# A change to a kernel

A Trainium2 kernel in raw Bass. Each change is traced through the code before it is run; then its result is given, and at the end why.

## The inputs

From the reference program:

~~~python
kernel_name = 'mk_xattn_ffn_d4_seqx_r8_a59b2f'
~~~

The reference program's inputs, by name, type and shape:

~~~text
x: float32 [32, 128, 128]
ctx_1024: float32 [32, 128, 128]
L0_xattn_Wg: float32 [128, 8]
L0_xattn_bg: float32 [8]
L0_xattn_W1: float32 [8, 128, 512]
L0_xattn_b1: float32 [8, 512]
L0_xattn_W2: float32 [8, 512, 128]
L0_xattn_b2: float32 [8, 128]
L0_ffn_centroids: float32 [8, 128]
L0_ffn_routing_bias: float32 [8]
L0_ffn_Wfc_r: float32 [8, 512, 128]
L0_ffn_Wproj_r: float32 [8, 128, 512]
L0_ffn_Wfc_sh: float32 [2, 512, 128]
L0_ffn_Wproj_sh: float32 [2, 128, 512]
L1_xattn_Wq: float32 [128, 128]
L1_xattn_bq: float32 [128]
L1_xattn_Wk: float32 [128, 128]
L1_xattn_bk: float32 [128]
L1_xattn_Wv: float32 [128, 128]
L1_xattn_bv: float32 [128]
L1_xattn_Wo: float32 [128, 128]
L1_xattn_bo: float32 [128]
L1_ffn_gate_w: float32 [8, 128]
L1_ffn_fc1_w: float32 [8, 512, 128]
L1_ffn_fc1_b: float32 [8, 1, 512]
L1_ffn_fc2_w: float32 [8, 512, 128]
L1_ffn_fc2_b: float32 [8, 1, 128]
L2_xattn_w_concat: float32 [128, 128]
L2_ffn_weight: float32 [128, 128]
L2_ffn_bias: float32 [128]
L3_xattn_Wq: float32 [16, 128, 8]
L3_xattn_Wk: float32 [16, 128, 8]
L3_xattn_Wv: float32 [16, 128, 8]
L3_xattn_Wo: float32 [128, 128]
L3_ffn_router_w: float32 [32, 128]
L3_ffn_router_bias: float32 [32]
L3_ffn_gate_w: float32 [32, 128, 128]
L3_ffn_up_w: float32 [32, 128, 128]
L3_ffn_down_w: float32 [32, 128, 128]
L3_ffn_sgate_w: float32 [512, 128]
L3_ffn_sup_w: float32 [512, 128]
L3_ffn_sdown_w: float32 [128, 512]
~~~

## The kernel

This version passes the check below. Parts that the changes do not touch are left out, as marked.

~~~python
from contextlib import ExitStack
import numpy as np
import concourse.bass as bass
from concourse import mybir
F32 = mybir.dt.float32
F32R = mybir.dt.float32r
BF16 = mybir.dt.bfloat16
F16 = mybir.dt.float16
FP8 = mybir.dt.float8e4
U32 = mybir.dt.uint32
I32 = mybir.dt.int32
ALU = mybir.AluOpType
# ... lines 13 to 15 left out
TILES = 32
N = TILES * D
CH = 512
CHUNKS = N // CH
# ... lines 20 to 33 left out
        self.sem, self.base, self.per, self.slots = sem, base, per, slots
        self.credit = per * slots
    def done(self, i):
        return i * self.per + (self.base + self.per * (1 + self.slots))
    def free(self, i):
        return i * self.per + (self.base + self.per)
class Chain:
    def __init__(self, sem):
        self.sem, self.count = sem, 0
# ... lines 43 to 50 left out
    def sb(self, name, shape, dt=F32, ctx=None):
        return (ctx or self.ctx).enter_context(self.nc.sbuf_tensor(name, shape, dt))
    def ps(self, name, ctx, shape=(128, CH), dt=F32):
        return ctx.enter_context(self.nc.psum_tensor(name, list(shape), dt))
    def counter(self, name, items, per=1, slots=2):
        if name not in self.counters:
            self.counters[name] = [self.ctx.enter_context(self.nc.semaphore(f"s_{name}")), 0]
        sem, base = self.counters[name]
        self.counters[name][1] += (items + slots) * per
        return Counter(sem, base, per, slots)
# ... lines 61 to 66 left out
def mm3(pe, out, ah, al, bh, bl, start=True, stop=True):
    pe.matmul(out, ah, bh, start=start, stop=False)
    pe.matmul(out, ah, bl, start=False, stop=False)
    return pe.matmul(out, al, bh, start=False, stop=stop)
def spread(ap, n):
    return ap.unsqueeze(2).to_broadcast([ap.shape[0], ap.shape[1], n])
def setup_phase(k, x, ctxT, router_w, router_b, logits):
    nc = k.nc
    with ExitStack() as here:
# ... lines 76 to 81 left out
        high = k.counter("high", CHUNKS)
        low = k.counter("low", CHUNKS)
        scored = k.counter("scored", CHUNKS)
        kept = k.counter("kept", CHUNKS)
# ... lines 86 to 123 left out
        def _(dve):
# ... lines 125 to 127 left out
            with dve.Fori(0, PAIRS) as it:
                for u in range(2):
# ... lines 130 to 137 left out
                    dve.tensor_tensor(
                        logits[:, cols(c, TPC * 8)].rearrange("p (t e) -> p t e", e=8),
                        ps[u][:, :TPC * 8].rearrange("p (t e) -> p t e", e=8),
                        br[:].unsqueeze(1).to_broadcast([128, TPC, 8]), ALU.add).then_inc(kept.sem, 1)
        @block.tensor
        def _(pe):
            pe.nop().then_inc(scored.sem, scored.credit)
            pe.wait_ge(loaded.sem, loaded.done(1))
            with pe.Fori(0, PAIRS) as it:
                for u in range(2):
                    c = it * 2 + u
                    pe.wait_ge(arrived[u].sem, arrived[u].done(it))
                    pe.wait_ge(kept.sem, kept.free(c))
# ... lines 151 to 166 left out
def norm_phase(k, name, add_y=False, routed=0, add_xn=False, router=None, quant=None, rows=False, columns=True):
    nc = k.nc
    turns = bool(columns or router or quant)
    with ExitStack() as here:
# ... lines 171 to 197 left out
        high = k.counter("high", CHUNKS * bool(columns or quant))
        low = k.counter("low", CHUNKS * bool(columns or quant))
        scored = k.counter("scored", CHUNKS * bool(router or quant))
        kept = k.counter("kept", CHUNKS * bool(router or quant))
# ... lines 202 to 211 left out
        if quant:
# ... lines 213 to 215 left out
            step = k.sb(f"{name}_step", [D, D], F32, here)
# ... lines 217 to 249 left out
        def _(act):
# ... lines 251 to 253 left out
            if add_y:
                with act.Fori(0, PAIRS) as it:
                    for u in range(2):
# ... lines 257 to 259 left out
                        act.activation(ystage[:, u], k.Y[:, cols(c)], ACT.Copy).then_inc(staged.sem, 1)
# ... lines 261 to 264 left out
            with act.Fori(0, PAIRS) as it:
                for u in range(2):
                    c = it * 2 + u
                    act.wait_ge(turned.sem, turned.done(c))
                    if columns or quant:
                        act.wait_ge(low.sem, low.free(c))
                    if router:
                        act.wait_ge(scored.sem, scored.free(c))
                    act.activation(xs[:, u], psb[u][:], ACT.Copy).then_inc(taken.sem, 1)
                    if columns and not quant:
                        act.sem_inc(k.passed, 1)
                        act.activation(k.xn[:, 0, cols(c)], psb[u][:], ACT.Copy).then_inc(high.sem, 1)
                if quant:
                    for u in range(2):
                        c = it * 2 + u
                        act.wait_ge(scored.sem, scored.done(c))
                        act.wait_ge(kept.sem, kept.free(c))
                        act.activation(o16[:, u], psl[u][:], ACT.Copy).then_inc(rounded.sem, 1)
        @block.tensor
        def _(pe):
            for s in (returned, turned, scored):
                pe.nop().then_inc(s.sem, s.credit)
            if turns:
# ... lines 288 to 300 left out
                for i2 in range(PAIRS // 2):
                    for w in range(2):
# ... lines 303 to 310 left out
                        for u in range(2):
                            c = i2 * 4 + (2 * w + u)
                            if router:
                                pe.wait_ge(taken.sem, taken.done(c))
                                pe.wait_ge(kept.sem, kept.free(c))
# ... lines 316 to 319 left out
                            if quant:
                                pe.wait_ge(low.sem, low.done(c))
# ... lines 322 to 334 left out
        def _(dve):
# ... lines 336 to 340 left out
            if quant:
# ... lines 342 to 346 left out
                dve.tensor_tensor(wq[:], wf[:], step[:], ALU.subtract).then_inc(wquant.sem, 1)
# ... lines 348 to 390 left out
            def split(w):
                chunks = [(u, 2 * w + u) for u in range(2)]
                for u, c in chunks:
                    if columns or quant:
                        dve.wait_ge(taken.sem, taken.done(c))
                    if quant:
                        dve.tensor_copy(x8[:, u], xs[:, u], saturate=False).then_inc(high.sem, 1)
                        dve.wait_ge(high.sem, high.done(c))
                        dve.wait_ge(scored.sem, scored.free(c))
                        dve.tensor_copy(x16[:, u], x8[:, u]).then_inc(low.sem, 1)
                    elif columns:
                        dve.wait_ge(high.sem, high.done(c))
                        dve.tensor_tensor(k.xn[:, 1, cols(c)], xs[:, u], k.xn[:, 0, cols(c)].bitcast(F32),
                                                  ALU.subtract).then_inc(low.sem, 1)
                if quant:
                    for u, c in chunks:
                        dve.wait_ge(rounded.sem, rounded.done(c))
                        dve.tensor_scalar(k.Y[:, cols(c)], o16[:, u], bq[:], None, ALU.add).then_inc(kept.sem, 1)
                if router:
                    for u, c in chunks:
                        dve.wait_ge(scored.sem, scored.done(c))
                        out = logits[:, cols(c, TPC * E)]
                        if br_dram is None:
                            dve.tensor_copy(out, psl[u][:, :TPC * E]).then_inc(kept.sem, 1)
                        else:
                            dve.tensor_tensor(out.rearrange("p (t e) -> p t e", e=E),
                                                       psl[u][:, :TPC * E].rearrange("p (t e) -> p t e", e=E),
                                                       br[:].unsqueeze(1).to_broadcast([128, TPC, E]), ALU.add) \
                                                           .then_inc(kept.sem, 1)
# ... lines 420 to 463 left out
def route_phase(k, name, E, top, logits, rule, blocks, size=CH, bias=None, cap=None):
    nc = k.nc
    W = TILES * E
    L = TILES * (top if cap else 1)
    PARTS = N // size
    with ExitStack() as here:
# ... lines 470 to 476 left out
        before = k.sb(f"{name}_before", [128, 128], BF16, here)
# ... lines 478 to 482 left out
        steps = k.sb(f"{name}_steps", [128, PARTS], F32, here)
# ... lines 484 to 511 left out
        if bias is not None:
            @block.sync
            def _(sp):
                sp.nop().then_inc(loaded.sem, loaded.credit)
                sp.dma_start(br[:], bias.partition_broadcast(128)).then_inc(loaded.sem, 16)
# ... lines 517 to 553 left out
        def _(pe):
# ... lines 555 to 558 left out
            for b in range(banks):
                lo, hi = b * per, min(E, b * per + per)
                if cap is not None:
# ... lines 562 to 568 left out
        def _(dve):
            for s in (shifted, masks_ready):
                dve.nop().then_inc(s.sem, s.credit)
            if bias is not None:
# ... lines 573 to 578 left out
            elif rule == "softmax":
                link(dve, dve.tensor_reduce(red[:], v3(logits[:]), AX.X, ALU.max))
                dve.tensor_tensor(v3(eq[:]), v3(logits[:]), spread(red[:], E), ALU.subtract).then_inc(shifted.sem, 1)
# ... lines 582 to 599 left out
            if cap is not None:
# ... lines 601 to 612 left out
            if rule != "softmax":
                last = rule == "sigmoid"
                link(dve, dve.tensor_reduce(red[:], tops[:].rearrange("p j t -> p t j"), AX.X, ALU.max))
                dve.tensor_tensor(tops[:], tops[:], red[:].unsqueeze(1).to_broadcast([128, top, TILES]),
                                  ALU.subtract).then_inc(shifted.sem, 1)
# ... lines 618 to 624 left out
            for b in range(banks):
                part = slice(b * CH, min(E * L, b * CH + CH))
                n = part.stop - part.start
                link(dve, dve.tensor_tensor_scan(cum[:, part], chain_mask[:, part], ps_all[b][:, :n], 0.0,
                                                 ALU.mult, ALU.add))
                link(dve, dve.tensor_tensor(row[:, part], cum[:, part], ps_all[b][:, :n], ALU.subtract))
                link(dve, dve.tensor_tensor(row[:, part], row[:, part], ps_in[b][:, :n], ALU.add))
            by_e = row[:].rearrange("p (e l) -> p e l", l=L)
            total = cum[:].rearrange("p (e l) -> p e l", l=L)[:, :, L - 1]
            if cap is None:
                more = over[:, :E * PARTS].rearrange("p (e s) -> p e s", s=PARTS)
                link(dve, dve.tensor_tensor(more, spread(total, PARTS),
                                            steps[:].unsqueeze(1).to_broadcast([128, E, PARTS]), ALU.is_gt))
                link(dve, dve.tensor_reduce(nblk[:], more, AX.X, ALU.add))
                link(dve, dve.tensor_tensor_scan(upto[:], ones[:, :E], nblk[:], 0.0, ALU.mult, ALU.add))
                link(dve, dve.tensor_tensor(nblk[:], upto[:], nblk[:], ALU.subtract))
# ... lines 641 to 647 left out
            if cap is not None:
# ... lines 649 to 651 left out
            for j in range(top):
                if cap is not None:
                    mine = row[:].rearrange("p (e j t) -> p j t e", j=top, t=TILES)[:, j]
                    link(dve, dve.tensor_tensor(v3(eq[:]), v3(picks[:, j]), valid[:, j], ALU.mult))
                    link(dve, dve.tensor_reduce(ok[:, j], v3(eq[:]), AX.X, ALU.add))
                else:
                    mine = row[:].rearrange("p (e t) -> p t e", t=TILES)
                link(dve, dve.tensor_tensor(v3(eq[:]), v3(picks[:, j]), mine, ALU.mult))
                link(dve, dve.tensor_reduce(at[:, j], v3(eq[:]), AX.X, ALU.add))
            if cap is not None:
                link(dve, dve.tensor_tensor(k.gates[:, :top], k.gates[:, :top], ok[:], ALU.mult))
                link(dve, dve.tensor_tensor(at[:], at[:], spare[:], ALU.subtract))
# ... lines 664 to 673 left out
            link(dve, dve.tensor_tensor(begun, begun, past, ALU.subtract))
# ... lines 675 to 679 left out
def moe_phase(k, name, kind, E, top, blocks, w_dram, bias=None, shared=0, fixed=0):
    nc = k.nc
    FT = 4
    WC = 2 * FT * D
    UP = FT * D
    HB = 2 * CH
    func = {"relu": ACT.Relu, "gelu": ACT.Gelu}[kind]
    pre = CHUNKS * shared
    steps = pre + blocks
# ... lines 689 to 706 stand in the diff
        work = k.sb(f"{name}_work", [128, 3, TPC], F32, here)
        b1 = k.sb(f"{name}_b1", [128, 4, FT], F32, here) if bias else None
        b2 = k.sb(f"{name}_b2", [128, 4, 1], F32, here) if bias else None
        pst = k.ps(f"{name}_pst", here)
        psu = [k.ps(f"{name}_psu{u}", here, (128, HB)) for u in range(2)]
        psy = [k.ps(f"{name}_psy{u}", here) for u in range(2)]
        psz = k.ps(f"{name}_psz", here)
        per = 16 * (3 if bias else 1)
        sent = k.counter("rows_sent", TILES * top, 16, slots=0)
        w_in = [k.counter(f"w_in{v}", -(-(loads - v) // RAW), per, slots=1) for v in range(RAW)]
        x_in = [k.counter(f"x_in{v}", -(-(blocks - v) // ROWS_IN), 16, slots=1) for v in range(ROWS_IN)]
        y_out = [k.counter(f"y_out{v}", -(-(blocks - v) // 2), 16 * TPC, slots=0) for v in range(2)]
# ... lines 719 to 734 stand in the diff
        zout = k.counter("y_kept", outs, slots=1)
        block = here.enter_context(nc.Block())
        def load_of(t):
            return t % shared if t < pre else shared + (t - pre) // max(fixed, 1)
        def last_use(n):
            if n < shared:
                return pre - shared + n
            return pre + (n - shared + 1) * max(fixed, 1) - 1
        def out_of(t):
            return t // shared if t < pre else zb + t - pre
        def closes(t):
            return t >= pre or t % shared == shared - 1
        def last_step(o):
            return (o + 1) * shared - 1 if o < zb else pre + o - zb
        def sweeps(one):
            if pre:
                one(0, pre)
            one(pre, steps)
        @block.sync
        def _(sp):
            for s in w_in + x_in:
                sp.nop().then_inc(s.sem, s.credit)
            def fetch_weights(n):
# ... lines 758 to 764 stand in the diff
                    e = E + n
                elif fixed:
                    e = n - shared
                else:
                    e = sp.value_load(k.expert_of[0:1, n - shared:n - shared + 1], min_val=0, max_val=E - 1)
                sp.dma_start(raw[:, v], w_dram[:, bass.ds(e * WC, WC)]).then_inc(there.sem, 16)
                if bias:
                    sp.dma_start(b1[:, n % 4], bias[0][:, bass.ds(e * FT, FT)]).then_inc(there.sem, 16)
                    sp.dma_start(b2[:, n % 4], bias[1][:, bass.ds(e, 1)],
                                 allow_slow_non_contiguous=True).then_inc(there.sem, 16)
            def fetch_rows(b):
                there = x_in[b % ROWS_IN]
                if b >= ROWS_IN:
                    sp.wait_ge(turned.sem, turned.done(b - ROWS_IN))
# ... lines 779 to 791 stand in the diff
                    fetch_rows(b + ROWS_IN)
        @block.gpsimd
# ... lines 794 to 829 stand in the diff
        @block.tensor
        def _(pe):
            for s in (turned, first, second, zturned):
                pe.nop().then_inc(s.sem, s.credit)
            def turn(b):
                pe.wait_ge(x_in[b % ROWS_IN].sem, x_in[b % ROWS_IN].done(b // ROWS_IN))
                pe.wait_ge(xsplit.sem, xsplit.free(b))
# ... lines 837 to 839 left out
            def up(t):
                v = load_of(t) % 2
                if t < pre:
                    c = t // shared
                    ah, al = (k.xn[:, part, c * CH:c * CH + CH] for part in range(2))
                else:
                    b = t - pre
                    ah, al = xh[:, b % 2], xl[:, b % 2]
                    pe.wait_ge(xsplit.sem, xsplit.done(b))
                pe.wait_ge(up_low.sem, up_low.done(load_of(t)))
                for p in range(2):
                    pe.wait_ge(acted.sem, acted.free(2 * t + p))
                    for f in range(2):
                        w = slice((2 * p + f) * D, (2 * p + f) * D + D)
# ... lines 854 to 872 stand in the diff
                pe.wait_ge(zout.sem, zout.free(o))
                for i in range(TPC):
                    last = pe.transpose(psz[:, D * i:D * i + D], ys[:, o % 2, D * i:D * i + D], k.ident[:])
                last.then_inc(zturned.sem, 1)
            def one(lo, hi):
                if lo >= pre:
# ... lines 879 to 882 left out
                for t in range(lo, hi):
# ... lines 884 to 887 left out
                    if t > lo and closes(t - 1):
                        turn_back(out_of(t - 1))
                    down(t)
                turn_back(out_of(hi - 1))
            sweeps(one)
        @block.scalar
# ... lines 894 to 903 stand in the diff
                    act.wait_ge(first.sem, first.done(2 * (pre + b - 2) + 1))
                act.activation(xh[:, b % 2], pst[:], ACT.Copy).then_inc(xhigh.sem, 1)
            def curve(t):
# ... lines 907 to 919 stand in the diff
                if b < 0:
                    return
                act.wait_ge(zturned.sem, zturned.done(o))
                if b >= 2:
# ... lines 924 to 931 stand in the diff
                curve(lo)
                if lo >= pre and lo + 1 < hi:
                    keep_x(lo + 1 - pre)
                for t in range(lo, hi):
                    if lo >= pre and t + 2 < hi:
                        keep_x(t + 2 - pre)
                    if t + 1 < hi:
                        curve(t + 1)
                    if t > lo and closes(t - 1):
                        keep_rows(out_of(t - 1))
                keep_rows(out_of(hi - 1))
# ... lines 943 to 962 stand in the diff
            def place(b, step):
                row = xr[:, b % ROWS_IN]
                spare = top * N + b * CH
                mine = k.expert_at[:, b:b + 1]
                if step == 0:
                    dve.wait_ge(x_in[b % ROWS_IN].sem, x_in[b % ROWS_IN].done(b // ROWS_IN))
                    link(dve, dve.scalar_tensor_tensor(work[:, 0], row[:, :, D + 1], mine, row[:, :, D],
                                                       ALU.not_equal, ALU.add))
                elif step == 1:
                    link(dve, dve.scalar_tensor_tensor(work[:, 1], k.slot[:, :TPC], float(spare), work[:, 0],
                                                       ALU.add, ALU.subtract))
                elif step == 2:
                    link(dve, dve.scalar_tensor_tensor(work[:, 2], k.slot[:, :TPC], k.limit[:, b:b + 1], work[:, 1],
                                                       ALU.is_lt, ALU.mult))
                else:
                    if b >= IDX:
# ... lines 979 to 992 stand in the diff
                dve.wait_ge(zturned.sem, zturned.free(o))
                if bias:
                    dve.tensor_scalar(ys[:, o % 2], psy[o % 2][:], b2[:, n % 4], None, ALU.add).then_inc(evac.sem, 1)
                else:
                    dve.tensor_copy(ys[:, o % 2], psy[o % 2][:]).then_inc(evac.sem, 1)
            def add_shared(o):
                if o >= zb:
                    return
# ... lines 1001 to 1036 stand in the diff
                add_shared(out_of(hi - 1))
            sweeps(one)
def glu_phase(k, name, E, top, blocks, w_dram, shared):
    nc = k.nc
    WC = 3 * D
    UP = 2 * D
    SLOTS = 6
    pre = CHUNKS * shared
    steps = pre + blocks
    loads = shared + blocks
    AHEAD = 2
    ROWS_IN = 4
# ... lines 1049 to 1051 left out
    with ExitStack() as here:
        raw = k.sb(f"{name}_raw", [128, SLOTS, WC], F32, here)
        wh = k.sb(f"{name}_wh", [128, SLOTS, WC], F32R, here)
        wl = k.sb(f"{name}_wl", [128, SLOTS, WC], F32R, here)
# ... lines 1056 to 1059 left out
        hf = k.sb(f"{name}_hf", [128, 2, CH], F32, here)
        hh = k.sb(f"{name}_hh", [128, 4, CH], F32R, here)
        hl = k.sb(f"{name}_hl", [128, 4, CH], F32R, here)
# ... lines 1063 to 1069 left out
        psu = [k.ps(f"{name}_psu{u}", here, (128, 2 * CH)) for u in range(2)]
        psy = [k.ps(f"{name}_psy{u}", here) for u in range(2)]
        psz = k.ps(f"{name}_psz", here)
        sent = k.counter("rows_sent", TILES * top, 16, slots=0)
        w_in = [k.counter(f"w_in{v}", -(-(loads - v) // SLOTS), 16, slots=1) for v in range(SLOTS)]
# ... lines 1075 to 1079 left out
        whigh = k.counter("up_high", loads, slots=0)
        wlow = k.counter("up_low", loads)
        turned = k.counter("x_turned", blocks)
        xhigh = k.counter("x_high", blocks)
        xsplit = k.counter("x_split", blocks, slots=1)
        first = k.counter("first_product", steps)
        gated = k.counter("gated", steps)
        hidden = k.counter("hidden", steps)
        hhigh = k.counter("h_high", steps)
        hsplit = k.counter("h_split", steps)
        second = k.counter("second_product", steps, slots=4)
        evac = k.counter("y_evacuated", CHUNKS + blocks)
        zturned = k.counter("y_turned", CHUNKS)
        zout = k.counter("y_kept", CHUNKS, slots=1)
        block = here.enter_context(nc.Block())
        def load_of(t):
            return t % shared if t < pre else shared + t - pre
        def last_use(n):
            return pre - shared + n if n < shared else pre + n - shared
        def out_of(t):
            return t // shared if t < pre else CHUNKS + t - pre
        def closes(t):
            return t < pre and t % shared == shared - 1
        def opens(t):
# ... lines 1104 to 1106 left out
        def sweeps(one):
            one(0, pre)
            one(pre, steps)
        @block.sync
        def _(sp):
            for s in w_in + x_in:
                sp.nop().then_inc(s.sem, s.credit)
            def fetch_weights(n):
                v = n % SLOTS
                there = w_in[v]
# ... lines 1117 to 1122 left out
                sp.dma_start(raw[:, v], w_dram[:, bass.ds(e * WC, WC)]).then_inc(there.sem, 16)
            def fetch_rows(b):
                there = x_in[b % ROWS_IN]
# ... lines 1126 to 1128 left out
                sp.dma_start(xr[:, b % ROWS_IN], k.in_rows[b * B:b * B + B].rearrange("(t p) d -> p t d", p=D)) \
                    .then_inc(there.sem, 16)
# ... lines 1131 to 1135 left out
            for b in range(blocks):
                if shared + SLOTS + b < loads:
# ... lines 1138 to 1141 left out
        def _(pool):
# ... lines 1143 to 1147 left out
            def return_rows(b):
                pool.wait_ge(placed.sem, placed.done(b))
                pool.wait_ge(evac.sem, evac.done(CHUNKS + b))
# ... lines 1151 to 1158 left out
        def _(pe):
            for s in (turned, first, second, zturned):
                pe.nop().then_inc(s.sem, s.credit)
            def turn(b):
                pe.wait_ge(x_in[b % ROWS_IN].sem, x_in[b % ROWS_IN].done(b // ROWS_IN))
                pe.wait_ge(xsplit.sem, xsplit.free(b))
# ... lines 1165 to 1167 left out
            def up(t):
                v = load_of(t) % SLOTS
                if t < pre:
                    c = t // shared
                    ah, al = (k.xn[:, part, c * CH:c * CH + CH] for part in range(2))
                else:
                    b = t - pre
                    ah, al = xh[:, b % 2], xl[:, b % 2]
                    pe.wait_ge(xsplit.sem, xsplit.done(b))
                pe.wait_ge(wlow.sem, wlow.done(load_of(t)))
                pe.wait_ge(hidden.sem, hidden.free(t))
                n = width(t)
                for f in range(2):
                    w = slice(f * D, f * D + D)
                    last = mm3(pe, psu[t % 2][:, f * CH:f * CH + n], wh[:, v, w], wl[:, v, w], ah, al)
                last.then_inc(first.sem, 1)
            def down(t):
                v, o = load_of(t) % SLOTS, out_of(t)
                h = t % 4
                if opens(t):
                    pe.wait_ge(evac.sem, evac.free(o))
                pe.wait_ge(hsplit.sem, hsplit.done(t))
                w = slice(UP, WC)
# ... lines 1191 to 1197 left out
                last.then_inc(second.sem, 1)
            def turn_back(o):
                pe.wait_ge(evac.sem, evac.done(o))
                pe.wait_ge(zout.sem, zout.free(o))
# ... lines 1202 to 1223 left out
        def _(act):
            for s in (xhigh, gated, hhigh):
                act.nop().then_inc(s.sem, s.credit)
            def keep_x(b):
                act.wait_ge(turned.sem, turned.done(b))
                if b >= 2:
                    act.wait_ge(first.sem, first.done(pre + b - 2))
                act.activation(xh[:, b % 2], pst[:, :B], ACT.Copy).then_inc(xhigh.sem, 1)
            def curve(t):
                act.wait_ge(first.sem, first.done(t))
                act.wait_ge(hidden.sem, hidden.free(t))
                act.activation(gate[:, t % 2, :width(t)], psu[t % 2][:, :width(t)], ACT.Silu).then_inc(gated.sem, 1)
            def high(t):
                act.wait_ge(hidden.sem, hidden.done(t))
                act.wait_ge(second.sem, second.free(t))
                act.activation(hh[:, t % 4, :width(t)], hf[:, t % 2, :width(t)], ACT.Copy).then_inc(hhigh.sem, 1)
            def keep_rows(t):
                b, o = t - pre, out_of(t)
                act.wait_ge(second.sem, second.done(t))
                if b >= OUT:
                    act.wait_ge(y_out[b % OUT].sem, y_out[b % OUT].done(b // OUT - 1))
                act.activation(yr[:, b % OUT].rearrange("p t d -> p (t d)"), psy[o % 2][:, :B], ACT.Copy).then_inc(evac.sem, 1)
            def high_weights(n):
                v = n % SLOTS
                act.wait_ge(w_in[v].sem, w_in[v].done(n // SLOTS))
                if n >= SLOTS:
                    act.wait_ge(second.sem, second.done(last_use(n - SLOTS)))
                act.activation(wh[:, v], raw[:, v], ACT.Copy).then_inc(whigh.sem, 1)
            for n in range(SLOTS):
                high_weights(n)
            def one(lo, hi):
                blocks_too = lo >= pre
# ... lines 1256 to 1281 left out
        def _(dve):
            for s in (wlow, xsplit, hidden, hsplit, evac, zout):
                dve.nop().then_inc(s.sem, s.credit)
            def low(n):
                v = n % SLOTS
                dve.wait_ge(whigh.sem, whigh.done(n))
                dve.tensor_tensor(wl[:, v], raw[:, v], wh[:, v].bitcast(F32), ALU.subtract).then_inc(wlow.sem, 1)
            def split_x(b):
                dve.wait_ge(xhigh.sem, xhigh.done(b))
                dve.tensor_tensor(xl[:, b % 2], pst[:, :B], xh[:, b % 2].bitcast(F32), ALU.subtract).then_inc(xsplit.sem, 1)
            def place(b, steps):
                row = xr[:, b % ROWS_IN]
                spare = top * N + b * B
                if 0 in steps:
                    dve.wait_ge(x_in[b % ROWS_IN].sem, x_in[b % ROWS_IN].done(b // ROWS_IN))
                    link(dve, dve.scalar_tensor_tensor(match[:], row[:, :, D + 1:D + 1 + top], k.expert_at[:, b:b + 1],
                                                       nth[:].unsqueeze(1).to_broadcast([128, TPB, top]),
                                                       ALU.is_equal, ALU.mult))
                if 1 in steps:
                    link(dve, dve.tensor_reduce(work[:, 0], match[:], AX.X, ALU.add))
                if 2 in steps:
                    link(dve, dve.tensor_tensor(work[:, 0], work[:, 0], row[:, :, D], ALU.add))
                if 3 in steps:
                    link(dve, dve.scalar_tensor_tensor(work[:, 1], k.slot[:, :TPB], float(spare), work[:, 0],
                                                       ALU.add, ALU.subtract))
                if 4 in steps:
                    link(dve, dve.scalar_tensor_tensor(work[:, 2], k.slot[:, :TPB], k.limit[:, b:b + 1], work[:, 1],
                                                       ALU.is_lt, ALU.mult))
                if 5 in steps:
                    if b >= IDX:
                        dve.wait_ge(y_out[b % OUT].sem, y_out[b % OUT].done((b - IDX) // OUT))
                    dve.scalar_tensor_tensor(ids[:, b % IDX], k.slot[:, :TPB], float(spare), work[:, 2],
                                             ALU.add, ALU.subtract).then_inc(placed.sem, 1)
            def product(t):
                dve.wait_ge(gated.sem, gated.done(t))
                dve.wait_ge(hsplit.sem, hsplit.free(t))
                n = width(t)
                dve.tensor_tensor(hf[:, t % 2, :n], gate[:, t % 2, :n], psu[t % 2][:, CH:CH + n], ALU.mult).then_inc(hidden.sem, 1)
            def split_h(t):
                dve.wait_ge(hhigh.sem, hhigh.done(t))
                n = width(t)
                dve.tensor_tensor(hl[:, t % 4, :n], hf[:, t % 2, :n], hh[:, t % 4, :n].bitcast(F32), ALU.subtract) \
                    .then_inc(hsplit.sem, 1)
            def evacuate(t):
                o = out_of(t)
                dve.wait_ge(second.sem, second.done(t))
                dve.wait_ge(zturned.sem, zturned.free(o))
                dve.tensor_copy(ys[:, o % 2], psy[o % 2][:]).then_inc(evac.sem, 1)
            def add_shared(o):
                dve.wait_ge(zturned.sem, zturned.done(o))
                dve.tensor_tensor(k.X[:, cols(o)], k.X[:, cols(o)], psz[:], ALU.add).then_inc(zout.sem, 1)
# ... lines 1333 to 1335 left out
            def one(lo, hi):
                blocks_too = lo >= pre
# ... lines 1338 to 1374 left out
def attention_phase(k, name, kind, w_q=None, w_k=None, w_v=None, w_o=None, b_q=None, b_k=None, b_v=None, b_o=None,
# ... lines 1376 to 1380 left out
    BPC = TPC
    BODY = 2 * BPC
    NB = GROUPS if stable else 2
    with ExitStack() as here:
# ... lines 1385 to 1399 left out
        if project:
            wraw = k.Y[:, :3 * D]
            wh = k.sb(f"{name}_wh", [D, 3 * D], F32R, here)
            wl = k.sb(f"{name}_wl", [D, 3 * D], F32R, here)
        if stable:
            ptmp = k.scratch[:, 2 * CH:3 * CH]
            bias = k.sb(f"{name}_bias", [128, 3], F32, here)
# ... lines 1407 to 1476 left out
        def _(sp):
# ... lines 1478 to 1482 left out
            if stable:
                for n, b in enumerate((b_q, b_k, b_v)):
                    sp.dma_start(bias[:, n:n + 1], b).then_inc(loaded.sem, 16)
                sp.dma_start(bo, b_o.partition_broadcast(128)).then_inc(loaded.sem, 16)
            sp.dma_start(wo[:], w_o).then_inc(loaded.sem, 16)
            with sp.Fori(0, CHUNKS // 2) as i:
                for u in range(2):
# ... lines 1490 to 1499 left out
                    else:
                        for part in range(2):
                            sp.dma_start(mov_rows[:, bass.ds(c * (2 * CH) + part * CH, CH)]
                                         .rearrange("p (t q) -> p t q", q=D),
                                         k.context[:, cols(c, TPC), part, :].bitcast(F32)).then_inc(mov_out.sem, 16)
# ... lines 1505 to 1511 left out
                    for half in range(2):
# ... lines 1513 to 1516 left out
                        sp.wait_ge(score.sem, score.free(i * (4 * 8) + ((2 * u + half) * 8 + 23)))
                        sp.sem_inc(k.passed, 1)
                        for piece, part in enumerate((0, 1, 0)):
                            for h in range(4):
                                row = 4 * HD * piece + HD * h
                                tok = bass.ds(c * (2 * CH) + part * CH + 2 * D * half, 2 * D)
                                sp.dma_start(ring[row:row + HD, half, :, h, :].bitcast(F32),
                                             by_head[h][:, :, tok]).then_inc(masked[half].sem, 16)
# ... lines 1525 to 1573 left out
        def _(pe):
# ... lines 1575 to 1600 left out
            def scores(i, j, g):
                u, b, half = (j // BPC) % 2, j % BPC, (j // 2) % 2
# ... lines 1603 to 1874 left out
def _lay_out(v):
# ... lines 1876 to 1878 left out
    def first(w):
        return w.transpose(1, 0, 2)
    def second(w):
# ... lines 1882 to 1928 left out
~~~

## The check

Each version is built for the chip and then run in the instruction-level simulator with its race detector on. The run must end, and the outputs must be finite and agree with the reference within bounds. A version can fail by a data race, a semaphore race, a deadlock, NaN or inf, wrong values, a read of memory that it has not written, or a refusal by the build. The simulator fills memory that was never written with NaN and refuses most reads of bytes that still belong to an earlier tile. The race detector takes semaphore waits and drains, with what follows from them, as order. Queue order serves between TensorE's matmuls and transposes, except in the row-tile case below; on another engine it does not order a compute instruction's write after an earlier compute instruction's read, whatever the distance. It also counts as data races, when nothing orders them, two engines on one PSUM bank and 32-partition quadrant, reads included; two matmuls from different row tiles of one tiling mode into one bank and quadrant; and two Pool instructions in which different Q7 cores both read or both write the same 16 partitions, the cores being counted from each operand's start partition. A wait on an engine's compute instruction covers its earlier compute instructions. Most reads of SBUF or PSUM bytes last written under another tensor's name are refused, padding included.

## Change 1, to the kernel above

~~~diff
--- before.py
+++ after.py
@@ -689,18 +689,17 @@
     outs = (CHUNKS if shared else 0) + blocks
     loads = shared + blocks // max(fixed, 1)
     zb = outs - blocks
-    RAW = 3
+    RAW = 4
+    FIRST = 2
     ROWS_IN = 4
     with ExitStack() as here:
         raw = k.sb(f"{name}_raw", [128, RAW, WC], F32, here)
-        wh = k.sb(f"{name}_wh", [128, 2, WC], F32R, here)
-        wl = k.sb(f"{name}_wl", [128, 2, WC], F32R, here)
+        wh = k.sb(f"{name}_wh", [128, 2, UP], F32R, here)
+        wl = k.sb(f"{name}_wl", [128, 2, UP], F32R, here)
         xr = k.select[:, :2 * ROWS_IN * TPC * DW].bitcast(F32).rearrange("p (s t d) -> p s t d", s=ROWS_IN, d=DW)
         xh = k.sb(f"{name}_xh", [128, 2, CH], F32R, here)
         xl = k.sb(f"{name}_xl", [128, 2, CH], F32R, here)
-        hf = k.sb(f"{name}_hf", [128, 2, HB], F32, here)
-        hh = k.sb(f"{name}_hh", [128, 2, 2 * HB], F32R, here)
-        hl = k.sb(f"{name}_hl", [128, 2, 2 * HB], F32R, here)
+        hf = k.sb(f"{name}_hf", [128, 2, 2 * HB], F32, here)
         ys = k.sb(f"{name}_ys", [128, 2, CH], F32, here)
         yr = k.sb(f"{name}_yr", [128, 2, TPC, D], F32, here)
         ids = k.sb(f"{name}_ids", [128, IDX, TPC], U32, here)
@@ -719,16 +718,13 @@
         placed = k.counter("rows_placed", blocks, slots=0)
         link = k.chain("dve_steps")
         up_high = k.counter("up_high", loads - shared, slots=0)
-        shared_high = k.counter("shared_high", 2 * shared, slots=0)
+        shared_high = k.counter("shared_high", shared, slots=0)
         up_low = k.counter("up_low", loads)
-        down_high = k.counter("down_high", loads - shared, slots=0)
-        down_low = k.counter("down_low", loads)
         turned = k.counter("x_turned", blocks)
         xhigh = k.counter("x_high", blocks)
         xsplit = k.counter("x_split", blocks, slots=1)
         first = k.counter("first_product", 2 * steps)
         acted = k.counter("acted", 2 * steps)
-        hsplit = k.counter("h_split", 2 * steps)
         second = k.counter("second_product", steps)
         evac = k.counter("y_evacuated", outs)
         zturned = k.counter("y_turned", outs)
@@ -758,7 +754,7 @@
                 v = n % RAW
                 there = w_in[v]
                 if n >= RAW:
-                    sp.wait_ge(down_low.sem, down_low.done(n - RAW))
+                    sp.wait_ge(second.sem, second.done(last_use(n - RAW)))
                 if n >= 4 and bias:
                     sp.wait_ge(evac.sem, evac.done(out_of(last_use(n - 4))))
                 if n < shared:
@@ -779,13 +775,13 @@
                     sp.wait_ge(placed.sem, placed.done(b - ROWS_IN))
                 sp.dma_start(xr[:, b % ROWS_IN], k.in_rows[b * CH:b * CH + CH].rearrange("(t p) d -> p t d", p=D)) \
                     .then_inc(there.sem, 16)
-            for n in range(min(loads, shared + RAW)):
+            for n in range(min(loads, shared + FIRST)):
                 fetch_weights(n)
             sp.wait_ge(sent.sem, sent.done(TILES * top - 1))
             for b in range(ROWS_IN):
                 fetch_rows(b)
             for b in range(blocks):
-                n = shared + RAW + b // max(fixed, 1)
+                n = shared + FIRST + b // max(fixed, 1)
                 if n < loads and b % max(fixed, 1) == 0:
                     fetch_weights(n)
                 if b + ROWS_IN < blocks:
@@ -794,36 +790,25 @@
         def _(pool):
             pool.wait_ge(k.blank.sem, k.blank.done(BLANKS - 1))
             send_rows(k, pool, k.rows, top, sent.sem)
-            def high(n, part, kept, wait_sem, wait_for):
-                there = w_in[n % RAW]
-                pool.wait_ge(there.sem, there.done(n // RAW))
-                if wait_for is not None:
-                    pool.wait_ge(wait_sem, wait_for)
-                pool.tensor_copy(wh[:, n % 2, part], raw[:, n % RAW, part]).then_inc(kept.sem, 1)
             def up_for(b):
                 n = load_of(pre + b)
-                if b == 0 or n != load_of(pre + b - 1):
-                    high(n, slice(0, UP), up_high, first.sem, first.done(2 * last_use(n - 2) + 1) if n >= 2 else None)
-            def down_for(b):
-                n = load_of(pre + b)
-                if b == 0 or n != load_of(pre + b - 1):
-                    high(n, slice(UP, WC), down_high, second.sem, second.done(last_use(n - 2)) if n >= 2 else None)
+                if b > 0 and n == load_of(pre + b - 1):
+                    return
+                pool.wait_ge(w_in[n % RAW].sem, w_in[n % RAW].done(n // RAW))
+                if n >= 2:
+                    pool.wait_ge(first.sem, first.done(2 * last_use(n - 2) + 1))
+                pool.tensor_copy(wh[:, n % 2], raw[:, n % RAW, :UP]).then_inc(up_high.sem, 1)
             def return_rows(b):
                 pool.wait_ge(placed.sem, placed.done(b))
                 pool.wait_ge(zout.sem, zout.done(zb + b))
                 for i in range(TPC):
                     pool.indirect_dma_start(k.out_rows[:], bass.IndirectOffsetOnAxis(ap=ids[:, b % IDX, i:i + 1], axis=0),
                                             yr[:, b % 2, i], None).then_inc(y_out[b % 2].sem, 16)
-            up_for(0)
-            down_for(0)
-            up_for(1)
-            down_for(1)
-            up_for(2)
+            for b in range(2):
+                up_for(b)
             for b in range(blocks):
-                if b + 3 < blocks:
-                    up_for(b + 3)
                 if b + 2 < blocks:
-                    down_for(b + 2)
+                    up_for(b + 2)
                 return_rows(b)
             for v in range(2):
                 pool.wait_ge(y_out[v].sem, y_out[v].done((blocks - 1 - v) // 2))
@@ -854,19 +839,18 @@
                         last = mm3(pe, psu[p][:, f * CH:f * CH + CH], wh[:, v, w], wl[:, v, w], ah, al)
                     last.then_inc(first.sem, 1)
             def down(t):
-                v, o = load_of(t) % 2, out_of(t)
+                v, o = load_of(t) % RAW, out_of(t)
                 opens = t >= pre or t % shared == 0
-                pe.wait_ge(down_low.sem, down_low.done(load_of(t)))
                 if opens:
                     pe.wait_ge(evac.sem, evac.free(o))
                 for p in range(2):
-                    pe.wait_ge(hsplit.sem, hsplit.done(2 * t + p))
+                    pe.wait_ge(acted.sem, acted.done(2 * t + p))
                     for f in range(2):
                         n = 2 * p + f
                         w = slice(UP + n * D, UP + n * D + D)
                         h = slice(n * CH, n * CH + CH)
-                        last = mm3(pe, psy[o % 2][:], wh[:, v, w], wl[:, v, w], hh[:, t % 2, h], hl[:, t % 2, h],
-                                   start=opens and n == 0, stop=closes(t) and n == FT - 1)
+                        last = pe.matmul(psy[o % 2][:], raw[:, v, w], hf[:, t % 2, h],
+                                         start=opens and n == 0, stop=closes(t) and n == FT - 1)
                 last.then_inc(second.sem, 1)
             def turn_back(o):
                 pe.wait_ge(evac.sem, evac.done(o))
@@ -894,10 +878,10 @@
         def _(act):
             for s in (xhigh, acted):
                 act.nop().then_inc(s.sem, s.credit)
-            def high(n, part):
+            def high(n):
                 there = w_in[n % RAW]
                 act.wait_ge(there.sem, there.done(n // RAW))
-                act.activation(wh[:, n % 2, part], raw[:, n % RAW, part], ACT.Copy).then_inc(shared_high.sem, 1)
+                act.activation(wh[:, n % 2], raw[:, n % RAW, :UP], ACT.Copy).then_inc(shared_high.sem, 1)
             def keep_x(b):
                 act.wait_ge(turned.sem, turned.done(b))
                 if b >= 2:
@@ -907,13 +891,12 @@
                 n = load_of(t)
                 for p in range(2):
                     act.wait_ge(first.sem, first.done(2 * t + p))
-                    act.wait_ge(hsplit.sem, hsplit.free(2 * t + p))
                     act.wait_ge(second.sem, second.free(t))
-                    for dst in (hf[:, p], hh[:, t % 2, p * HB:p * HB + HB]):
-                        for f in range(2):
-                            half = slice(f * CH, f * CH + CH)
-                            by = b1[:, n % 4, 2 * p + f:2 * p + f + 1] if bias else 0.0
-                            last = act.activation(dst[:, half], psu[p][:, half], func, bias=by)
+                    for f in range(2):
+                        half = slice(f * CH, f * CH + CH)
+                        mine = slice((2 * p + f) * CH, (2 * p + f) * CH + CH)
+                        by = b1[:, n % 4, 2 * p + f:2 * p + f + 1] if bias else 0.0
+                        last = act.activation(hf[:, t % 2, mine], psu[p][:, half], func, bias=by)
                     last.then_inc(acted.sem, 1)
             def keep_rows(o):
                 b = o - zb
@@ -924,8 +907,7 @@
                     act.wait_ge(y_out[b % 2].sem, y_out[b % 2].done(b // 2 - 1))
                 act.activation(yr[:, b % 2].rearrange("p t d -> p (t d)"), psz[:], ACT.Copy).then_inc(zout.sem, 1)
             for n in range(shared):
-                high(n, slice(0, UP))
-                high(n, slice(UP, WC))
+                high(n)
             def one(lo, hi):
                 if lo >= pre:
                     keep_x(lo - pre)
@@ -943,20 +925,16 @@
             sweeps(one)
         @block.vector
         def _(dve):
-            for s in (up_low, down_low, xsplit, hsplit, evac, zout):
+            for s in (up_low, xsplit, evac, zout):
                 dve.nop().then_inc(s.sem, s.credit)
-            def low(n, part, there, i, kept):
+            def low(n, there, i):
                 dve.wait_ge(there.sem, there.done(i))
-                dve.tensor_tensor(wl[:, n % 2, part], raw[:, n % RAW, part], wh[:, n % 2, part].bitcast(F32),
-                                  ALU.subtract).then_inc(kept.sem, 1)
+                dve.tensor_tensor(wl[:, n % 2], raw[:, n % RAW, :UP], wh[:, n % 2].bitcast(F32),
+                                  ALU.subtract).then_inc(up_low.sem, 1)
             def low_up(t):
                 n = load_of(t)
                 if t == pre or n != load_of(t - 1):
-                    low(n, slice(0, UP), up_high, n - shared, up_low)
-            def low_down(t):
-                n = load_of(t)
-                if t == pre or n != load_of(t - 1):
-                    low(n, slice(UP, WC), down_high, n - shared, down_low)
+                    low(n, up_high, n - shared)
             def split_x(b):
                 dve.wait_ge(xhigh.sem, xhigh.done(b))
                 dve.tensor_tensor(xl[:, b % 2], pst[:], xh[:, b % 2].bitcast(F32), ALU.subtract).then_inc(xsplit.sem, 1)
@@ -979,14 +957,6 @@
                         dve.wait_ge(y_out[b % 2].sem, y_out[b % 2].done((b - IDX) // 2))
                     dve.scalar_tensor_tensor(ids[:, b % IDX], k.slot[:, :TPC], float(spare), work[:, 2],
                                              ALU.add, ALU.subtract).then_inc(placed.sem, 1)
-            def split_h(t, extra=None):
-                for p in range(2):
-                    part = slice(p * HB, p * HB + HB)
-                    dve.wait_ge(acted.sem, acted.done(2 * t + p))
-                    dve.tensor_tensor(hl[:, t % 2, part], hf[:, p], hh[:, t % 2, part].bitcast(F32), ALU.subtract) \
-                        .then_inc(hsplit.sem, 1)
-                    if extra is not None:
-                        place(extra, p + 1)
             def evacuate(o):
                 n = load_of(last_step(o))
                 dve.wait_ge(second.sem, second.done(last_step(o)))
@@ -1001,36 +971,25 @@
                 dve.wait_ge(zturned.sem, zturned.done(o))
                 dve.tensor_tensor(k.X[:, cols(o)], k.X[:, cols(o)], psz[:], ALU.add).then_inc(zout.sem, 1)
             for n in range(shared):
-                low(n, slice(0, UP), shared_high, 2 * n, up_low)
-                low(n, slice(UP, WC), shared_high, 2 * n + 1, down_low)
+                low(n, shared_high, n)
             def one(lo, hi):
                 blocks_too = lo >= pre
                 if blocks_too:
-                    low_up(lo)
-                    split_x(0)
-                    low_down(lo)
-                    if lo + 1 < hi:
-                        low_up(lo + 1)
-                    for step in range(4):
-                        place(0, step)
-                split_h(lo)
-                if blocks_too and lo + 1 < hi:
-                    split_x(1)
-                    for step in range(4):
-                        place(1, step)
+                    for b in range(min(2, blocks)):
+                        low_up(pre + b)
+                        split_x(b)
+                        for step in range(4):
+                            place(b, step)
                 for t in range(lo, hi):
+                    if blocks_too and t + 2 < hi:
+                        low_up(t + 2)
+                        place(t + 2 - pre, 0)
+                        split_x(t + 2 - pre)
                     if t > lo and closes(t - 1):
                         evacuate(out_of(t - 1))
                     if blocks_too and t + 2 < hi:
-                        low_up(t + 2)
-                        split_x(t + 2 - pre)
-                        place(t + 2 - pre, 0)
-                    if t + 1 < hi:
-                        split_h(t + 1, t + 2 - pre if blocks_too and t + 2 < hi else None)
-                        if blocks_too:
-                            low_down(t + 1)
-                        if blocks_too and t + 2 < hi:
-                            place(t + 2 - pre, 3)
+                        for step in range(1, 4):
+                            place(t + 2 - pre, step)
                     if t > lo and closes(t - 1):
                         add_shared(out_of(t - 1))
                 evacuate(out_of(hi - 1))
~~~

### Trace

1. The hunks, in order.
 - Setup: `RAW` 3 to 4, new `FIRST = 2`; `raw` grows to 4 slots of WC, `wh` and `wl` shrink to UP, `hf` becomes [128, 2, 2*HB], `hh` and `hl` go.
 - Counters: `shared_high` halves; `down_high`, `down_low`, `hsplit` go.
 - sync: the reuse wait of a `raw` slot moves from `down_low` to `second`; the prefetch becomes shared + 2.
 - gpsimd: only the up half is copied; the prologue is `up_for(0)`, `up_for(1)`; the loop runs `up_for(b + 2)` and then `return_rows(b)`.
 - tensor: `down` is one F32 matmul on `raw` and `hf` into `psy`, waiting on `acted`.
 - scalar: `high` copies only UP; `curve` writes `hf` once, without the `hsplit` wait.
 - vector: `low` loses its part; `split_h` and `low_down` go; in the loop `low_up(t + 2)`, `place(.., 0)` and `split_x` now precede `evacuate(out_of(t - 1))`.

2. Space. WC = 2*4*128 = 1024 floats, 4 KiB. `raw` gains 4 KiB, `wh` and `wl` lose 4 KiB each, `hf` goes from 8 to 16 KiB, `hh` and `hl` drop 16 KiB each. The net is 28 KiB less, so space closes.

3. Is the new operand pair of `pe.matmul(psy[o % 2][:], raw[:, v, w], hf[:, t % 2, h], ...)` legal? Both are F32 in SBUF, the stationary is 128 by 128, the moving is 128 by 512, and the output is 512 fp32, one PSUM bank as the Trainium skill's PSUM page requires. The slice `w` runs from UP + n*128 up to UP + 512 = 1024 = WC, inside `raw`. `h` ends at 4*512 = 2048 = 2*HB. The start flag is on n == 0 of an opening step only. Closed.

4. Are the bytes of `raw` landed when `down` reads them? `up(t)` waits `up_low.done(load_of(t))`; `low` waits `up_high` or `shared_high`; each copier waits `there.done(n // RAW)`. The order follows through those waits to the DMA's completion. Slot `load_of(t) % RAW` matches `raw[:, v]` with `v = n % RAW` in the fetch. Closed.

5. Can a fetch overwrite `raw` under a reader? For n >= 4, sync waits `second.done(last_use(n - RAW))`. That covers the down matmuls. The same PE queue ran the matching `up` earlier, after `up_low`, so the pool or scalar copy and the vector subtraction are also behind it. Closed.

6. `hf[:, t % 2]`: `curve(t)` writes after `second.free(t)`, which is the completion of step t - 2 with two slots. The readers of step t - 2 in `down` are done. `psu[p]` is rewritten by `up` after `acted.free(2*t + p)`, two items back, the same p. The last activation carries the increment and a wait on it covers the earlier ones. Closed.

7. `wl[:, n % 2]`: the vector write for n waits `up_high`, behind the pool's `first.done(2 * last_use(n - 2) + 1)`. The PE readers of the old slot are finished. Closed.

8. Do the sync loads stay ahead? With shared = 0 and one load per block, loads 0 and 1 come first, then load b + 2 at loop trip b. Trip 0 fetches load 2 without a wait, trip 1 load 3, trip 2 load 4 after `second.done(last_use(0))`. Before load 3 is issued, trip 0 runs `fetch_rows(4)`, which waits `turned` and `placed` of block 0, both early. Load 3 arrives; nothing there stalls blocks 0 to 3.

9. Is the pool's order consistent with the vector's? Written out for the block sweep with pre = lo and every block having its own load (fixed = 0).
 Pool: `up_for(0)`, `up_for(1)`; b = 0: `up_for(2)`, `return_rows(0)`; b = 1: `up_for(3)`, `return_rows(1)`.
 Vector: `low_up` of blocks 0 and 1 with `split_x` and `place`; t = pre: `low_up(pre + 2)`, `place(2, 0)`, `split_x(2)`, no evacuation since t > lo is false, then place steps 1 to 3; t = pre + 1: `low_up(pre + 3)`, `place(3, 0)`, `split_x(3)`, and only then `evacuate(out_of(pre))`.

10. Trip t = pre. `low_up(pre + 2)` waits `up_high.done(2)`. The pool posts it in `up_for(2)` after the up product of block 0, before `return_rows(0)`. This trip passes.

11. Trip t = pre + 1. `low_up(pre + 3)` calls `low(n, up_high, n - shared)` with n - shared = 3, so the vector waits for the fourth real `up_high` increment. Only the pool's `up_for(3)` posts it; the scalar engine's `high` posts `shared_high` alone. `up_for(3)` is at b = 1, behind `return_rows(0)` in the pool's in-order stream.

12. What does `return_rows(0)` wait for? `placed.done(0)` is met by the prologue. `pool.wait_ge(zout.sem, zout.done(zb + 0))` needs the increment for output zb. `add_shared` returns at once for `o >= zb`, so the increment comes from the scalar's `keep_rows(zb)`, which begins with `act.wait_ge(zturned.sem, zturned.done(o))`. `zturned` for zb is posted by the PE's `turn_back(zb)`, whose first line is `pe.wait_ge(evac.sem, evac.done(o))`. `evac` for zb is posted only by the vector's `evacuate(zb)`.

13. Does any credit or earlier increment fill that gap? `done(i)` is base + per*(1 + slots + i) and the credit is per*slots, so `zout.done(zb)` needs zb + 1 real increments. The shared outputs give zb of them. The next is `keep_rows(zb)`. The same count holds for `evac`. No slack exists.

14. Is `evacuate(out_of(pre))` issued anywhere before t = pre + 1? The guard `if t > lo and closes(t - 1)` first holds at t = pre + 1, and the call stands after `low_up(t + 2)` there. The last call, `evacuate(out_of(hi - 1))`, follows the loop. So the vector waits on the pool, the pool on the scalar, the scalar on the PE, and the PE on the vector. The cycle is closed. The removed lines had `up_for(b + 3)` ahead of `return_rows(b)` and `low_up(t + 2)` after `evacuate`, so neither edge closed then.

15. Does `fixed` above 0 escape? With fixed = F, `low_up(t + 2)` acts when block t + 2 opens a new load. The pool posts that copy at b = t, behind `return_rows(t - 1)`, which needs `evacuate` of block t - 1, again after `low_up(t + 2)`. Any new load at block 3 or later meets the same cycle. Only a run without such a block would avoid it, and the call's arguments are left out.

16. Remaining places: `place` steps 1 to 3 after `evacuate` keep their `link` order, and `split_x(b)` still waits `xhigh`. The shared sweep uses no pool copies and runs through.

17. Weighing: memory order, space and operands close. The wait cycle is certain on every schedule once block 3 needs its own weights, and it stands before any output is written. The forecast is a hang at vector trip pre + 1.

Verdict before the run: it deadlocks (chance of passing: 3 in 100).

### Result

The version deadlocked.

~~~text
DeadlockException: Deadlock detected!
simulate(): machine quiescent with 8 timeline(s) still parked — deadlock:
  The program has branches, so an instruction said to be still to come may never run.
  Core 0: DVE is stuck at I-2896 (TensorTensor, kernel.py:932): s_up_high (Sem144) is 3 and must be >= 4. PL I-1352 (TensorCopy, kernel.py:800) would add 1, but comes 9 instructions after I-1339, where PL is stuck; 149 more instructions would add to it.
  Core 0: PL is stuck at I-1339 (RegisterMove, just before kernel.py:805): s_y_kept (Sem155) is 1 and must be >= 2. ACT I-2570 (Activation, kernel.py:908) would add 1, but ACT is stuck at it; 80 more instructions would add to it.
  Core 0: SP is stuck at I-668 (TensorLoad, kernel.py:765): s_y_evacuated (Sem153) is 2 and must be >= 3. ACT I-29003 (Activation, kernel.py:1204) would add 1, but comes 2701 instructions after I-2570, where ACT is stuck; 175 more instructions would add to it.
  Core 0: ACT is stuck at I-2570 (Activation, kernel.py:908): s_y_turned (Sem154) is 2 and must be >= 3. PE I-1810 (Matmult, kernel.py:859) would add 1, but comes 4 instructions after I-1806, where PE is stuck; 80 more instructions would add to it.
  Core 0: PE is stuck at I-1806 (EventSemaphore, just before kernel.py:859): s_y_evacuated (Sem153) is 2 and must be >= 3. DVE I-2904 (TensorScalarPtr, kernel.py:965) would add 1, but comes 5 instructions after I-2896, where DVE is stuck; 175 more instructions would add to it.
~~~

## Trying a fix

Steps 11 to 14 found it. DVE needs `s_up_high` >= 4, the fourth copy, which PL posts in `up_for(3)` behind `return_rows(0)`. PL needs `s_y_kept` >= 2; ACT needs `s_y_turned` >= 3; PE needs `s_y_evacuated` >= 3, which DVE posts only after its wait.

~~~diff
--- before.py
+++ after.py
@@ -805,9 +805,9 @@
                     pool.indirect_dma_start(k.out_rows[:], bass.IndirectOffsetOnAxis(ap=ids[:, b % IDX, i:i + 1], axis=0),
                                             yr[:, b % 2, i], None).then_inc(y_out[b % 2].sem, 16)
-            for b in range(2):
+            for b in range(3):
                 up_for(b)
             for b in range(blocks):
-                if b + 2 < blocks:
-                    up_for(b + 2)
+                if b + 3 < blocks:
+                    up_for(b + 3)
                 return_rows(b)
             for v in range(2):
~~~

`up_for(b + 3)` now precedes `return_rows(b)`, so `low_up(t + 2)` needs no return later than block t - 2. The early copy needs the first product of block b + 1 and load b + 3; that load waits at most for `second` and `evac` of block b - 1, both reachable. ACT had passed `keep_x(3)`, so the turns precede `turn_back`. The slots keep their guards and space is unchanged. The remaining risk is a race or value fault that the hang hid. Chance of passing: 86 in 100.

The patched version passed the check.

The run confirms that `up_for(b + 3)` before `return_rows(b)` breaks the ring, with no second fault in the simulator; the patched version was not run on a chip. The patch cures the fault. It gives up the change's two-block pool lookahead and keeps the new vector order.

The forecast's "waits at most for `second` and `evac` of block b - 1" is too narrow: SP first passes `fetch_rows(b + 4)`, which waits for `turned` and `placed` of block b.

## Why change 1 failed

The rule comes from the code: each engine runs its own stream in order, so no increment may stand behind a wait that depends on something the engine needing it does only after its own wait for that increment. Before the change the pool copied three blocks ahead, and `low_up(t + 2)` followed the evacuation.

A chip would hang too. The hang page of the Trainium skill names an unsatisfiable set of semaphore waits as a usual cause, and nothing in this ring depends on the simulator.

The trace in hindsight. Steps 11 to 14 decided it, and they hold.

Step 8 gives load 4 only the wait `second.done(last_use(0))`. With `bias` set, `evac.done(out_of(last_use(n - 4)))` also applies, and SP is parked at a wait for that value. It is a bystander: the ring does not need it. The claim about blocks 0 to 3 stands.

Steps 9 and 15 rested on left-out call arguments. The result settles that a fourth load exists and is reached. The thresholds for `y_kept` and `y_turned` fit zb = 0, so the shared sweep of step 16 likely did not take place here. The patched version keeps the lines of steps 2 to 7 and passed, which agrees with them. The trace named no second fault, and the run showed none.

To carry over. When a change lowers a producer's lookahead or moves a consumer's wait ahead of work that other engines wait for, such as an evacuation, write both in-order streams for the first trips and for a general one. Check that no needed increment sits behind a wait which depends on work that the consumer reaches only after its wait for that increment.
